# A change to a kernel

A Trainium2 kernel in raw Bass. Each change is traced through the code before it is run; then its result is given, and at the end why.

## The reference

~~~python
import numpy as np
import jax
import jax.numpy as jnp
def _softmax(x, axis=-1):
    return jax.nn.softmax(x, axis=axis)
def _gelu(x):
    return jax.nn.gelu(x, approximate=True)
def _silu(x):
    return jax.nn.silu(x)
def _sigmoid(x):
    return jax.nn.sigmoid(x)
def _layernorm(x, axis=-1, eps=1e-05):
    m = jnp.mean(x, axis=axis, keepdims=True)
    v = jnp.var(x, axis=axis, keepdims=True)
    return (x - m) / jnp.sqrt(v + eps)
def _scatter_add(tgt, idx, src, axis=0):
    return tgt.at[idx].add(src)
def _segment_sum(src, seg, n):
    return jax.ops.segment_sum(src, seg, n)
kernel_name = 'mk_cond_resid_d2_seqx_r4_bf2331'
def setup_inputs(seed: int=0):
    np.random.seed(seed)
    _w = jnp.asarray
    def _rec_inputs():
        import jax
        import jax.numpy as jnp
        _rk = jax.random.key(seed)
        x = 7.22e-05 + 1 * jax.random.normal(jax.random.fold_in(_rk, 1), (8, 256, 1024), jnp.float32)
        _lenS = 256 - jax.random.randint(jax.random.fold_in(_rk, 7), (8,), 0, max(1, 256 // 4) + 1, jnp.int32)
        _lenS2 = 256 - jax.random.randint(jax.random.fold_in(_rk, 8), (8,), 0, max(1, 256 // 4) + 1, jnp.int32)
        condB_coeff = 0.00219231 + 0.0100837 * jax.random.normal(jax.random.fold_in(_rk, 11), (8,), jnp.float32)
        itok_B_2_6 = jax.random.randint(jax.random.fold_in(_rk, 13), (8,), 2, 7, jnp.int32)
        _validS = jnp.arange(256)[None, :] < _lenS[:, None]
        _validS2 = jnp.arange(256)[None, :] < _lenS2[:, None]
        _causal = jnp.tril(jnp.ones((256, 256), dtype=bool))
        mask_Bx4096x4096_ik1 = jnp.where(jnp.ones((8, 1024, 1024), dtype=bool), 1, 0).astype(jnp.int32)
        return (x, condB_coeff, itok_B_2_6, mask_Bx4096x4096_ik1)
    x, condB_coeff, itok_B_2_6, mask_Bx4096x4096_ik1 = _rec_inputs()
    def _L0_cond_setup():
        import jax, jax.numpy as jnp
        import numpy as np
        B, S, D_IN, D_OUT = (4, 128, 1024, 1024)
        key = jax.random.key(seed)
        k1, k2, k3, k4, k5 = jax.random.split(key, 5)
        hidden_states = jax.random.normal(k1, (B, S, D_IN), dtype=jnp.float32)
        W = jax.random.normal(k2, (D_OUT, D_IN), dtype=jnp.float32) * 0.02
        b = jax.random.normal(k3, (D_OUT,), dtype=jnp.float32) * 0.02
        coeff = jax.random.normal(k4, (B,), dtype=jnp.float32) * 0.01
        mask = jax.random.randint(k5, (B, D_IN, D_OUT), 0, 2, dtype=jnp.int32)
        return {'hidden_states': hidden_states, 'W': W, 'b': b, 'coeff': coeff, 'mask': mask}
    _L0_cond_all = _L0_cond_setup()
    _L0_cond_in = {k: v for k, v in _L0_cond_all.items() if k in ('W', 'b')}
    del _L0_cond_all
    def _L1_cond_setup():
        import jax, jax.numpy as jnp
        import numpy as np
        B, N, H, F = (4, 128, 1024, 2752)
        L, R, RANK = (1, 16, 16)
        SCALE = 0.5
        key = jax.random.key(seed)
        ks = jax.random.split(key, 12)
        nrm = lambda k, shape, fan: jax.random.normal(k, shape, jnp.float32) * fan ** (-0.5)
        inp = {'x': jax.random.normal(ks[0], (B, N, H), jnp.float32), 'W_gate': nrm(ks[1], (F, H), H), 'W_up': nrm(ks[2], (F, H), H), 'W_down': nrm(ks[3], (H, F), F), 'A_gate': nrm(ks[4], (L, R, RANK, H), H), 'B_gate': nrm(ks[5], (L, R, F, RANK), RANK), 'A_up': nrm(ks[6], (L, R, RANK, H), H), 'B_up': nrm(ks[7], (L, R, F, RANK), RANK), 'A_down': nrm(ks[8], (L, R, RANK, F), F), 'B_down': nrm(ks[9], (L, R, H, RANK), RANK), 'lora_indices': jax.random.randint(ks[10], (B,), 0, R), 'layer_idx': 0}
        return inp
    _L1_cond_all = _L1_cond_setup()
    _L1_cond_in = {k: v for k, v in _L1_cond_all.items() if k in ('W_gate', 'W_up', 'W_down', 'A_gate', 'B_gate', 'A_up', 'B_up', 'A_down', 'B_down')}
    del _L1_cond_all
    return {'x': x, 'condB_coeff': condB_coeff, 'itok_B_2_6': itok_B_2_6, 'mask_Bx4096x4096_ik1': mask_Bx4096x4096_ik1, 'L0_cond_W': _L0_cond_in['W'], 'L0_cond_b': _L0_cond_in['b'], 'L1_cond_W_gate': _L1_cond_in['W_gate'], 'L1_cond_W_up': _L1_cond_in['W_up'], 'L1_cond_W_down': _L1_cond_in['W_down'], 'L1_cond_A_gate': _L1_cond_in['A_gate'], 'L1_cond_B_gate': _L1_cond_in['B_gate'], 'L1_cond_A_up': _L1_cond_in['A_up'], 'L1_cond_B_up': _L1_cond_in['B_up'], 'L1_cond_A_down': _L1_cond_in['A_down'], 'L1_cond_B_down': _L1_cond_in['B_down']}
def reference(x, condB_coeff, itok_B_2_6, mask_Bx4096x4096_ik1, L0_cond_W, L0_cond_b, L1_cond_W_gate, L1_cond_W_up, L1_cond_W_down, L1_cond_A_gate, L1_cond_B_gate, L1_cond_A_up, L1_cond_B_up, L1_cond_A_down, L1_cond_B_down):
    import jax
    import jax.numpy as jnp
    def _L0_cond_ref(hidden_states, W, b, coeff, mask):
        import jax, jax.numpy as jnp
        import numpy as np
        B, S, D_IN, D_OUT = (4, 128, 1024, 1024)
        output = jnp.einsum('bsi,oi->bso', hidden_states, W) + b
        sign = (2 * mask - 1).astype(hidden_states.dtype)
        diff = jnp.einsum('bsi,bio->bso', hidden_states, sign)
        return output + diff * coeff[:, None, None]
    def _L1_cond_ref(x, W_gate, W_up, W_down, A_gate, B_gate, A_up, B_up, A_down, B_down, lora_indices, layer_idx):
        import jax, jax.numpy as jnp
        import numpy as np
        B, N, H, F = (4, 128, 1024, 2752)
        L, R, RANK = (1, 16, 16)
        SCALE = 0.5
        def lora_add(base, inp, A, B):
            Ab = A[layer_idx][lora_indices]
            Bb = B[layer_idx][lora_indices]
            t = jnp.einsum('bri,bni->bnr', Ab, inp)
            return base + jnp.einsum('bor,bnr->bno', Bb, t) * SCALE
        gate = lora_add(jnp.einsum('bnh,fh->bnf', x, W_gate), x, A_gate, B_gate)
        up = lora_add(jnp.einsum('bnh,fh->bnf', x, W_up), x, A_up, B_up)
        act = jax.nn.silu(gate) * up
        down = lora_add(jnp.einsum('bnf,hf->bnh', act, W_down), act, A_down, B_down)
        return down
    x = x + _L0_cond_ref(x, L0_cond_W, L0_cond_b, condB_coeff, mask_Bx4096x4096_ik1)
    x = x + _L1_cond_ref(x, L1_cond_W_gate, L1_cond_W_up, L1_cond_W_down, L1_cond_A_gate, L1_cond_B_gate, L1_cond_A_up, L1_cond_B_up, L1_cond_A_down, L1_cond_B_down, itok_B_2_6, 0)
    return x
_drawn_inputs = setup_inputs
def setup_inputs(seed=0):
    import zlib
    import numpy as np
    out = dict(_drawn_inputs(seed))
    spreads = {}
    factors = {'L0_cond_b': 2.909}
    for name, (base, spread) in spreads.items():
        noise = np.random.default_rng([zlib.crc32(name.encode()), seed]).standard_normal(out[name].shape)
        drawn = base * np.exp(spread * noise) if base else spread * noise
        out[name] = jnp.asarray(drawn.astype(out[name].dtype))
    for name, factor in factors.items():
        out[name] = (out[name] * factor).astype(out[name].dtype)
    return out
~~~

## The kernel

This version passes the check below. Parts that the changes do not touch are left out, as marked.

~~~python
from contextlib import ExitStack
import numpy as np
import concourse.bass as bass
from concourse import mybir
P = 128
B, S, H, F, ADAPTERS, RANK = 8, 256, 1024, 2752, 16, 16
LORA_SCALE = 0.5
BLOCKS, HALVES = 2, 2
N = HALVES * S
HT = H // P
KQ = HT // 2
FT = -(-F // P)
HALF = F % P
PAIRS = F // P
KP = PAIRS // 2
SEGS, SEGK = 5, 2
HP = HT // 2
assert 2 * HALF == P and FT == PAIRS + 1 and SEGS * SEGK == KP
# ... lines 19 to 30 stand in the diff
OPERANDS = ["b11", "b21", "b22", "t2", "t1", "t3", "t4"]
MOVING = {"p1": "b11", "p5": "t1", "p6": "t2", "p3": "b22", "p7": "t3", "p2": "b21", "p4": "t4",
          "q1": "b11", "q2": "b21", "q3": "b22", "q4": "t2"}
STORED = {MOVING[u]: i for i, u in enumerate(PRODUCTS)}
KP_ENTRIES = ["b12", "b11", "t1", "b22", "b21", "t3", "t2", "t4"]
# ... lines 36 to 39 left out
def pe_order():
    order = [("s", m) for m in range(2 * len(first_stage_order()))]
    for s in range(BLOCKS):
        order += [("g", s, 0, "p1"), ("g", s, 0, "p2")] + [("ta", s, k) for k in range(KQ)]
        order += [("g", s, 0, "p5")] + [("ta", s, k) for k in range(KQ, HT)]
        order += [("g", s, 0, u) for u in FIRST_PRODUCTS[3:]]
        for f in range(1, PAIRS):
            order += [("g", s, f, u) for u in PRODUCTS[:4]] + [("td", s, f - 1)]
# ... lines 48 to 50 left out
        for seg in range(SEGS):
# ... lines 52 to 59 left out
class Plan:
    def __init__(self):
        order = pe_order()
        self.done = {key: i + 1 for i, key in enumerate(order)}
        self.items = [key for key in order if key[0] in ("g", "d", "l")]
        self.index = {key: n for n, key in enumerate(self.items)}
# ... lines 66 to 68 left out
    def next_cells(self, last, is_wide, ring):
        if not is_wide:
            return [(last + 1) % ring]
        first = (last + 2) // 2 * 2 % ring
        return [first, first + 1]
    def place_items(self):
        self.slot, self.slot_free = {}, {}
        cell_user, last = {}, -1
        for key in self.items:
# ... lines 78 to 89 left out
        for key in self.items:
# ... lines 91 to 121 left out
def build(nc, x, mask, coeff, w0, bias, wgu, wgu_half, wd, wd_left, a_gu, a_down, b_gu, b_down, idx, ident, own,
# ... lines 123 to 127 left out
    at, done, slot_of, entry = plan.index, plan.done, plan.slot, plan.entry
# ... lines 129 to 135 left out
    with ExitStack() as ctx:
        def sb(stack, name, shape, dt):
            return stack.enter_context(nc.sbuf_tensor(name, shape, dt))
        def sem(name):
            return ctx.enter_context(nc.semaphore(name))
# ... lines 141 to 144 left out
        bias_sb = sb(ctx, "bias_sb", [P, HT], f32)
# ... lines 146 to 152 left out
        with ExitStack() as first:
            xs = [sb(first, f"xs{s}", [P, HT * 2, 2 * N], f32r) for s in range(BLOCKS)]
            m_raw = sb(first, "m_raw", [P, M_RING, H], f32)
            m_hi = sb(first, "m_hi", [P, S_RING, H], f32r)
            m_lo = sb(first, "m_lo", [P, S_RING, H], f32r)
            w_in = sb(first, "w_in", [P, 2, H], f32)
            x_in = sb(first, "x_in", [P, XIN_RING, N], f32)
            x1_out = sb(first, "x1_out", [P, X1_RING, N], f32)
# ... lines 161 to 164 left out
        with ExitStack() as ring:
# ... lines 166 to 168 left out
            with ExitStack() as gate:
# ... lines 170 to 175 left out
                p1c = sb(gate, "p1c", [P, N], f32)
                p5c = sb(gate, "p5c", [P, N], f32)
                u2c = sb(gate, "u2c", [P, N], f32)
                g1 = sb(gate, "g1", [P, N], f32)
# ... lines 180 to 203 left out
        ps = [ctx.enter_context(nc.psum_tensor(f"ps{i}", [P, N], f32)) for i in range(8)]
# ... lines 205 to 222 left out
        pe_done = sem("pe_done")
        coeff_in, ident_in, late_in, idx_in = sem("coeff_in"), sem("ident_in"), sem("late_in"), sem("idx_in")
        coeffs_ready = sem("coeffs_ready")
        x0_loaded, x_loaded = sems("x0_loaded", 2 * HT), sems("x_loaded", XIN_RING)
        xh_ready, xl_ready = sem("xh_ready"), sem("xl_ready")
        w_loaded, w_ident = sems("w_loaded", 2), sem("w_ident")
        m_loaded = sems("m_loaded", M_RING)
        sign_ready, m_ready, m_hi_ready, m_lo_ready = sem("sign_ready"), sem("m_ready"), sem("m_hi_ready"), sem("m_lo_ready")
        x1_made = sem("x1_made")
        x1_stored = sems("x1_stored", X1_RING)
        fx_loaded = sems("fx_loaded", FX_RING)
        form_t, form_h, form_l = sem("form_t"), sem("form_h"), sem("form_l")
        raw_loaded = sems("raw_loaded", D_RAW)
        s_made, hi_ready, lo_ready = sem("s_made"), sem("hi_ready"), sem("lo_ready")
        a_loaded, ad_loaded, b_loaded = sem("a_loaded"), sem("ad_loaded"), sems("b_loaded", 2)
        lw_h, lw_l = sem("lw_h"), sem("lw_l")
        bw_h, bw_l = sem("bw_h"), sem("bw_l")
        ta_low, ta_sum, ta_own, t_hi, t_top = (sem(n) for n in ("ta_low", "ta_sum", "ta_own", "t_hi", "t_top"))
        t_ready, t_neg_ready = sem("t_ready"), sem("t_neg_ready")
        copied, c_made, silu_made, a_made = sem("copied"), sem("c_made"), sem("silu_made"), sem("a_made")
        tm, ot_h, ot_l = sem("tm"), sem("ot_h"), sem("ot_l")
        ot_stored = sems("ot_stored", OT_RING)
        a21_h, a21_l = sem("a21_h"), sem("a21_l")
        td_low, td_sum, td_pick, td_hi, td_ready = (sem(n) for n in ("td_low", "td_sum", "td_pick", "td_hi", "td_ready"))
# ... lines 247 to 265 stand in the diff
        stored, slot_user = [0] * OT_RING, {}
        for s in range(BLOCKS):
            names = [(s, kp, n) for kp in range(KP) for n in KP_ENTRIES] + [(s, KP, "b12"), (s, KP, "b11")]
            for i, e in enumerate(names):
                slot = (i + 1) % OT_RING
                ot_index[e], ot_slot[e], ot_before[e] = len(ot_index), slot, slot_user.get(slot)
                slot_user[slot] = e
                ot_turn[e] = stored[slot]
                stored[slot] += e[1] < KP and e[2] != "b12"
# ... lines 275 to 279 left out
        def left_bank(h, half):
            return ps[(0, 6, 3)[h % 3] + half]
# ... lines 282 to 306 left out
        def lw_use(key):
            _, s, i = key
# ... lines 309 to 322 left out
        def _(sp):
# ... lines 324 to 419 left out
        def _(pool):
# ... lines 421 to 426 left out
            def load_a_gu(adapter):
                for b in range(4):
                    src = a_gu[ds(adapter[b], 1), :, :].rearrange("a p (m n) -> (a p) m n", m=2)
                    dst = a_in[:, :, :].rearrange("p (h m b) n -> p h m b n", m=2, b=HALVES)[:, b // 2, :, b % 2, :]
# ... lines 431 to 515 left out
        def _(act):
            def copy(o, i):
                return nc.scalar.activation(o, i, ACT.Copy)
            def sign(m):
                s, o, b = chunks[m]
                act.wait_ge(m_loaded[m % M_RING], 16 * (m // M_RING + 1))
                nc.scalar.activation(m_raw[:, m % M_RING, :], m_raw_i[:, m % M_RING, :], ACT.Identity,
                                     bias=ncoeff[:, 4 * s + b:4 * s + b + 1], scale=coeff2[:, 4 * s + b:4 * s + b + 1]
                                     ).then_inc(sign_ready, 1)
            def matrix_hi(m):
                act.wait_ge(m_ready, m + 1)
                if m >= S_RING:
                    act.wait_ge(pe_done, done["s", m - S_RING])
                copy(m_hi[:, m % S_RING, :], m_raw[:, m % M_RING, :]).then_inc(m_hi_ready, 1)
            def x_hi(j):
# ... lines 531 to 538 left out
                    act.wait_ge(x_loaded[n % XIN_RING], 16 * (n // XIN_RING + 1))
                    src = x_in[:, n % XIN_RING, :]
                copy(xs[s][:, 2 * k, h * N:(h + 1) * N], src).then_inc(xh_ready, 1)
            def finish_x1(q):
                s, o, h = tiles1[q]
# ... lines 544 to 550 stand in the diff
                    act.wait_ge(form_t, form_t_count(s, name, k))
                else:
                    n = fx_index[s, (name, k)]
                    act.wait_ge(fx_loaded[n % FX_RING], 16 * (n // FX_RING + 1))
                copy(op_b[:, op_at(name, k, 0), :], fx_ap(s, (name, k))).then_inc(form_h, 1)
            def lora_a(key):
                _, s, i = key
                use = lw_use(key)
                if use >= LW_RING:
                    act.wait_ge(pe_done, done[lw_keys[use - LW_RING]])
                r = use % LW_RING * HALVES
                if key[0] == "ta":
                    act.wait_ge(a_loaded, 16 * 4 * (s + 1))
                    dst = lw[:, r:r + 2, 0:2 * R2].rearrange("p h (m r) -> p h m r", r=RANK)
                    src = a_in[:, :, i * RANK:(i + 1) * RANK].rearrange("p (h m) r -> p h m r", h=HALVES)
                    copy(dst, src).then_inc(lw_h, 1)
                else:
                    act.wait_ge(ad_loaded, 16 * 4 * (s + 1))
                    dst = lw[:, r:r + 2, :].rearrange("p h (b q r) -> p (h b) q r", q=4, r=RANK)
                    src = ad_in[:, :, i * RANK:(i + 1) * RANK]
                    copy(dst[:, :, 0, :], src)
                    copy(dst[:, :, 1, :], src).then_inc(lw_h, 1)
# ... lines 573 to 580 left out
            def prep(key):
                if plan.slot_free[key]:
                    act.wait_ge(pe_done, plan.slot_free[key])
                if key[0] == "l":
                    _, s, h = key
# ... lines 586 to 602 left out
                copy(slot_ap(hi, key), src).then_inc(hi_ready, 1)
            def operand_hi(e, src):
                if ot_before[e]:
                    s, kp, name = ot_before[e]
                    if kp == KP:
                        act.wait_ge(pe_done, last_left(s))
                    elif name in TD_TILE:
                        act.wait_ge(pe_done, done["td", s, 2 * kp + TD_TILE[name]])
                    if ot_turn[e]:
                        act.wait_ge(ot_stored[ot_slot[e]], 16 * ot_turn[e])
                copy(ot[:, 2 * ot_slot[e], :], src).then_inc(ot_h, 1)
            def form_t_gu(s):
                act.wait_ge(pe_done, done["ta", s, HT - 1])
                for n, half in enumerate((1, 0)):
                    low, t = ((u2, a32[:, 0, :]), (g1, g2))[n]
                    copy(low[0:2 * R2, :], ps[6 + half][2 * R2:4 * R2, :]).then_inc(ta_low, 1)
                    act.wait_ge(ta_own, 2 * (2 * s + n + 1))
                    for dst, r in ((t_gate[half], 0), (t_up[half], R2)):
                        copy(dst[R2:2 * R2, :], t[r:r + R2, :]).then_inc(t_hi, 1)
                act.wait_ge(t_ready, 4 * s + 2)
                nc.scalar.activation(t_neg[:, :], t_up[1][:, :], ACT.Copy, scale=-1.0).then_inc(t_neg_ready, 1)
            def store(s, hp, u):
                row, half = {"p3": (0, 1), "p7": (1, 1), "p2": (0, 0), "p4": (1, 0)}[u]
# ... lines 626 to 631 stand in the diff
                    n = HALVES * s + half
                    if n:
                        act.wait_ge(td_ready, 2 * n)
                    for b in range(2):
                        r, cols = 2 * DR * b, slice(b * S, (b + 1) * S)
                        nc.scalar.activation(td_w[r:r + DR, 0, cols], ps[6 + half][r + DR:r + 2 * DR, cols], ACT.Copy,
                                             scale=LORA_SCALE).then_inc(td_low, 1)
                    act.wait_ge(td_sum, 2 * (n + 1))
                    copy(td_h[:, :], td_w[0:DR, 1, :]).then_inc(td_hi, 1)
            def evict(key):
# ... lines 642 to 653 stand in the diff
                    elif u == "p1" and f % 2:
                        act.wait_ge(tm, tm_count(s, f // 2, "t1"))
                        operand_hi((s, f // 2, "t1"), t_sum[:, :])
                    if u == "q1":
                        lora_a(("td", s, PAIRS - 1))
                elif u == "p5":
                    if f:
                        act.wait_ge(c_made, c_count(s, f - 1, "c22"))
                    copy(p5c[:, :], ps[3 * (f % 2) + 1][:, :]).then_inc(copied, 1)
                    if f:
                        lora_a(("td", s, f - 1))
                elif u == "p6":
                    copy(u2c[:, :], ps[3 * (f % 2)][:, :]).then_inc(copied, 1)
                elif u == "p3":
                    act.wait_ge(c_made, c_count(s, f, "c12"))
                    nc.scalar.activation(g2[:, :], g2[:, :], ACT.Silu).then_inc(silu_made, 1)
                elif u == "p7":
                    if f > 1 and f % 2 == 0:
                        for name, src in (("t2", t_sum[:, :]), ("t4", a32[:, 0, :])):
# ... lines 673 to 680 stand in the diff
                    act.wait_ge(a_made, a_count(s, f, 0))
                    operand_hi((s, f // 2, ("b11", "b21")[f % 2]), a32[:, 0, :])
                    lora_b(s, f + 1)
                if u in ("q2", "q4"):
                    half = int(u == "q4")
                    gate, silu = ((g1, u2), (g2, p5c))[half]
                    act.wait_ge(c_made, c_count(s, f, ("c11", "c12")[half]))
                    nc.scalar.activation(silu[HALF:P, :], gate[0:HALF, :], ACT.Silu).then_inc(silu_made, 1)
                    act.wait_ge(a_made, a_count(s, f, half))
                    copy(act21[0:HALF, half * N:(half + 1) * N], a32[0:HALF, 0, :])
                    copy(act_t[0:HALF, half * N:(half + 1) * N], a32[0:HALF, 0, :]).then_inc(a21_h, 1)
                    if u == "q2":
                        lora_a(("td", s, PAIRS))
            act.wait_ge(coeffs_ready, 1)
            nc.scalar.activation(silu_warm[:, :], coeff_sb[:, 0:1], ACT.Silu)
# ... lines 696 to 726 left out
            for key in plan.items:
                if key[0] == "g" and key[2:] == (0, "p1"):
# ... lines 729 to 733 left out
                        form_hi(s, "b11", k)
                    for k in range(2):
                        lora_a(("ta", s, k))
                    for k in range(KQ):
# ... lines 738 to 743 stand in the diff
                if key[0] == "g" and key[2:] == (0, "p1"):
                    for k in range(KQ):
                        form_hi(s, "t1", k)
                if key[0] == "g" and key[2:] == (0, "p2"):
# ... lines 748 to 754 left out
                if key[0] == "g" and key[2:] == (0, "p5"):
                    form_t_gu(s)
                if key[0] == "d" and key[2:] == (0, 0, "p7"):
                    form_t_down(key[1])
                if key[0] == "d" and key[2] == SEGS - 1:
                    late = {"p1": ("p2", 1), "p5": ("p4", 1), "p7": ("p3", 0), "p4": ("p7", 0)}.get(key[4])
# ... lines 761 to 768 left out
        def _(dve):
            def sub(o, a, b):
                return nc.vector.tensor_tensor(o, a, b, ALU.subtract)
            def add(o, a, b):
                return nc.vector.tensor_tensor(o, a, b, ALU.add)
# ... lines 774 to 788 left out
            def x_lo(j):
# ... lines 790 to 792 left out
                cols = slice(h * N, (h + 1) * N)
                sub(xs[s][:, 2 * k + 1, cols], src, xs[s][:, 2 * k, cols]).then_inc(xl_ready, 1)
            def form_make(s, name, k):
# ... lines 796 to 800 left out
                if name == "t1":
                    loaded("t1b")
                    end = sub(own_ap, own_ap, fx_ap(s, ("t1b", k)))
                elif name == "t3":
                    loaded("b22")
                    end = sub(own_ap, fx_ap(s, ("b22", k)), own_ap)
                elif name == "t2":
                    dve.wait_ge(form_t, form_t_count(s, "t3", k))
                    end = add(own_ap, fx_ap(s, ("t3", k)), own_ap)
                else:
                    dve.wait_ge(form_t, form_t_count(s, "t2", k))
                    end = sub(own_ap, own_ap, fx_ap(s, ("t2", k)))
# ... lines 813 to 817 left out
            def lora_a(key):
                _, s, i = key
# ... lines 820 to 838 left out
            def make_first(g):
                if g[0] == "l":
                    return
                first = "sum" if g[0] == "g" and g[2] == PAIRS else "s1"
# ... lines 843 to 879 left out
            def operand_lo(e, src):
                dve.wait_ge(ot_h, ot_index[e] + 1)
                slot = 2 * ot_slot[e]
                sub(ot[:, slot + 1, :], src, ot[:, slot, :]).then_inc(ot_l, 1)
            def form_t_gu(s):
                for n, half in enumerate((1, 0)):
# ... lines 886 to 890 left out
                    for b in range(2):
                        cols = slice(b * S, (b + 1) * S)
# ... lines 893 to 899 left out
            def form_t_down(s):
                for half in range(HALVES):
                    n = HALVES * s + half
                    dve.wait_ge(td_low, 2 * (n + 1))
                    for b in range(2):
                        r, cols = 2 * DR * b, slice(b * S, (b + 1) * S)
# ... lines 906 to 917 left out
            def evict(key):
                _, s, f, u = key
                x_ps, y_ps, z_ps = ps[3 * (f % 2)], ps[3 * (f % 2) + 1], ps[3 * (f % 2) + 2]
# ... lines 921 to 929 left out
                elif u == "p3":
                    dve.wait_ge(pe_done, done[key])
                    dve.wait_ge(copied, copy_count(s, f, "p6"))
                    if f:
                        dve.wait_ge(a_made, a_count(s, f - 1, 0))
                    else:
                        dve.wait_ge(t_ready, 4 * (s + 1))
                    add(g2[:, :], u2c[:, :], y_ps[:, :]).then_inc(c_made, 1)
                elif u == "p7":
                    dve.wait_ge(pe_done, done[key])
                    dve.wait_ge(copied, copy_count(s, f, "p5"))
                    add(u2[:, :], x_ps[:, :], p5c[:, :]).then_inc(c_made, 1)
                    dve.wait_ge(silu_made, silu_count(s, f, 1))
                    dve.wait_ge(c_made, c_count(s, f, "c22"))
                    if f > 1 and f % 2 == 0:
                        dve.wait_ge(ot_l, ot_index[s, kp - 1, "t3"] + 1)
                    mult(odd_or_even(f), g2[:, :], u2[:, :]).then_inc(a_made, 1)
                    if f > 1 and f % 2 == 0:
# ... lines 948 to 961 stand in the diff
                        dve.wait_ge(ot_l, ot_index[s, kp - 1, "t4"] + 1)
                    mult(a32[:, 0, :], g1[:, :], x_ps[:, :]).then_inc(a_made, 1)
                    operand_lo((s, kp, ("b11", "b21")[f % 2]), a32[:, 0, :])
                    dve.wait_ge(a_made, a_count(s, f, 0))
# ... lines 966 to 971 left out
                    elif f < PAIRS - 1:
                        sub(t_sum[:, :], a32[:, 1, :], a32[:, 0, :]).then_inc(tm, 1)
                    lora_b(s, f + 1)
                if u in ("q2", "q4"):
                    half = int(u == "q4")
                    gate, silu, first, second = ((g1, u2, p1c, z_ps), (g2, p5c, p1c, y_ps))[half]
                    dve.wait_ge(pe_done, done[key])
                    dve.wait_ge(copied, copy_count(s, f, "p1"))
                    add(gate[:, :], first[:, :], second[:, :]).then_inc(c_made, 1)
                    dve.wait_ge(c_made, c_count(s, f, ("c11", "c12")[half]))
                    dve.wait_ge(silu_made, silu_count(s, f, half))
                    mult(a32[0:HALF, 0, :], silu[HALF:P, :], gate[HALF:P, :]).then_inc(a_made, 1)
                    dve.wait_ge(a_made, a_count(s, f, half))
                    dve.wait_ge(a21_h, HALVES * s + half + 1)
                    cols = slice(half * N, (half + 1) * N)
                    sub(act21[HALF:P, cols], a32[0:HALF, 0, :], act21[0:HALF, cols]).then_inc(a21_l, 1)
                    if u == "q2":
                        lora_a(("td", s, PAIRS))
            def add_down(key):
                _, s, seg, hp, u = key
# ... lines 992 to 1005 stand in the diff
            def add_left(key):
                _, s, h = key
                dve.wait_ge(pe_done, done[key])
                for half in range(HALVES):
                    dst = acc[:, h, half * N:(half + 1) * N]
                    if h == 0 and half == 0:
                        dve.wait_ge(d_added, d_count(s, 0, HP - 1, "p4"))
                    add(dst, dst, left_bank(h, half)[:, :]).then_inc(left_added, 1)
# ... lines 1014 to 1047 left out
            for key in plan.items:
                if key[0] == "g" and key[2:] == (0, "p1"):
# ... lines 1050 to 1053 left out
                        lora_a(("ta", s, k))
                    for k in range(KQ):
                        form_lo(s, "b21", k)
                    if s:
                        for h in range(HT):
# ... lines 1059 to 1066 stand in the diff
                    prep(plan.items[ready])
                    ready += 1
                if key[0] == "g" and key[2:] == (0, "p1"):
                    form_make(s, "t1", 0)
                    for k in range(1, KQ):
# ... lines 1072 to 1074 left out
                if key[0] == "g" and key[2:] == (0, "p2"):
# ... lines 1076 to 1084 left out
                if key[0] == "g" and key[2:] == (0, "p5"):
                    form_t_gu(s)
                if key[0] == "d" and key[2:] == (0, 0, "p7"):
                    form_t_down(key[1])
        @block.tensor
        def _(pe):
            mm = nc.tensor.matmul
            def mm_new(dst, weight, v, start=False, stop=False):
                return mm(dst, weight, v, start=start, stop=stop)
            def mm_on(dst, weight, v, start=False, stop=False):
                return mm(dst, weight, v, start=False, stop=stop, skip_group_check=True)
# ... lines 1096 to 1118 stand in the diff
                if f > 1:
                    if u in ("p1", "q1"):
# ... lines 1121 to 1129 stand in the diff
                elif u == "p7":
                    pe.wait_ge(copied, copy_count(s, f, "p6"))
                elif u == "p4":
                    pe.wait_ge(c_made, c_count(s, f, "c22"))
                pe.wait_ge(lo_ready, at[key] + 1)
                high, low, name = slot_ap(hi, key), slot_ap(lo, key), MOVING[u]
                loras = {"p3": [(y_ps, b_w[:, 2, :], t_gate[1])], "p7": [(x_ps, b_w[:, 3, :], t_up[1])],
                         "p2": [(z_ps, b_w[:, 0, :], t_gate[0])] if f else [],
                         "p4": [(x_ps, b_w[:, 1, :], t_up[0]), (x_ps, b_w[:, 3, :], t_neg)],
                         "q2": [(z_ps, b_w[:, 0, :], t_gate[0]), (z_ps, b_w[:, 1, :], t_up[0])],
                         "q4": [(y_ps, b_w[:, 2, :], t_gate[1]), (y_ps, b_w[:, 3, :], t_up[1])]}.get(u, [])
                if u == "p4" and f == 0:
                    loras.append((z_ps, b_w[:, 0, :], t_gate[0]))
                for k in range(KQ):
                    if f == 0:
                        pe.wait_ge(form_l, form_count(s, name, k))
                    w, i = slice(k * P, (k + 1) * P), op_at(name, k, 0)
# ... lines 1147 to 1158 left out
                    end = mm_to(dst[:, :], low[:, w], op_b[:, i, :], stop=k == KQ - 1)
                end.then_inc(pe_done, 1)
            def a_gate_up(s, k):
# ... lines 1162 to 1167 left out
                for half in range(HALVES):
                    tiles = [op_at(n, k % KQ, low) for n in names[half] for low in range(2)]
                    for i in tiles:
                        end = mm(ps[6 + half][:, :], lw_ap(("ta", s, k), half), op_b[:, i, :],
                                 start=k == 0 and i == tiles[0], stop=k == HT - 1 and i == tiles[-1])
                end.then_inc(pe_done, 1)
            def a_down_act(s, f):
# ... lines 1175 to 1178 left out
                if f == PAIRS:
                    pe.wait_ge(a21_l, HALVES * (s + 1))
                    for half in range(HALVES):
                        end = mm(ps[6 + half][:, :], lw_ap(key, half), act21[:, half * N:(half + 1) * N],
                                 start=False, stop=True)
                    end.then_inc(pe_done, 1)
# ... lines 1185 to 1187 left out
                for half, name in enumerate((top, low)):
                    slot = 2 * ot_slot[s, f // 2, name]
                    for i in (slot, slot + 1):
                        end = mm(ps[6 + half][:, :], lw_ap(key, half), ot[:, i, :], start=f == 0 and i == slot,
                                 stop=False)
                end.then_inc(pe_done, 1)
            def down(s, seg, hp, u):
                key = ("d", s, seg, hp, u)
# ... lines 1196 to 1217 stand in the diff
                high, low, name = slot_ap(hi, key), slot_ap(lo, key), MOVING[u]
                for kp in range(SEGK):
                    if hp == 0:
                        pe.wait_ge(opd_loaded[opd_sem(seg, name, kp)], 16 * opd_turn(s, seg))
                    w, i = slice(kp * P, (kp + 1) * P), opd_at(seg, name, kp, 0)
                    mm_to(dst[:, :], high[:, w], op_d[:, i, :], start=first and kp == 0)
                    mm_to(dst[:, :], high[:, w], op_d[:, i + 1, :])
                    end = mm_to(dst[:, :], low[:, w], op_d[:, i, :], stop=kp == SEGK - 1)
                end.then_inc(pe_done, 1)
            def left(s, h):
                key = ("l", s, h)
                if h == 0:
                    pe.wait_ge(d_added, d_count(s, 0, HP - 2, "p4"))
                elif h == 1:
                    pe.wait_ge(td_sum, 2 * HALVES * (s + 1))
                elif h == 2:
                    pe.wait_ge(d_added, d_count(s, 0, HP - 1, "p4"))
# ... lines 1235 to 1238 left out
                for half in range(HALVES):
                    dst, i = left_bank(h, half), 2 * ot_slot[s, KP, ("b11", "b12")[half]]
# ... lines 1241 to 1246 left out
                    for b in range(2):
                        cols, v = slice(half * N + b * S, half * N + (b + 1) * S), 2 * half + b
                        end = mm(dst[:, b * S:(b + 1) * S], low[:, v * P:(v + 1) * P], act_t[:, cols], start=False,
# ... lines 1250 to 1258 left out
    def pad_f(a, axis, before=0):
        zeros = np.zeros_like(np.take(a, range(HALF), axis))
        full, half = np.split(a, [F - HALF], axis)
# ... lines 1262 to 1304 left out
~~~

## The check

Each version is built for the chip and then run in the instruction-level simulator with its race detector on. The run must end, and the outputs must be finite and agree with the reference within bounds. A version can fail by a data race, a semaphore race, a deadlock, NaN or inf, wrong values, a read of memory that it has not written, or a refusal by the build. The simulator fills memory that was never written with NaN and refuses most reads of bytes that still belong to an earlier tile. The race detector takes semaphore waits and drains, with what follows from them, as order. Queue order serves between TensorE's matmuls and transposes, except in the row-tile case below; on another engine it does not order a compute instruction's write after an earlier compute instruction's read, whatever the distance. It also counts as data races, when nothing orders them, two engines on one PSUM bank and 32-partition quadrant, reads included; two matmuls from different row tiles of one tiling mode into one bank and quadrant; and two Pool instructions in which different Q7 cores both read or both write the same 16 partitions, the cores being counted from each operand's start partition. A wait on an engine's compute instruction covers its earlier compute instructions. Most reads of SBUF or PSUM bytes last written under another tensor's name are refused, padding included.

## Change 1, to the kernel above

~~~diff
--- before.py
+++ after.py
@@ -19,12 +19,13 @@
 R2 = HALVES * RANK
 TR = 3 * R2
 DR = 2 * RANK
-S_RING, M_RING = 4, 6
+S_RING, M_RING, S_BANKS = 4, 6, 6
 G_RING, D_RING = 4, 8
 D_RAW = 14
 OT_RING, FX_RING, LW_RING, X1_RING, XIN_RING = 3, 6, 2, 3, 2
 PRODUCTS = ["p1", "p5", "p6", "p3", "p7", "p2", "p4"]
 FIRST_PRODUCTS = ["p1", "p2", "p5", "p6", "p3", "p7", "p4"]
+ADDED = ["p5", "p6", "p3", "p7", "p2", "p4"]
 FUSED = ["q1", "q2", "q3", "q4"]
 WEIGHT = {"p1": "a11", "p5": "s1", "p6": "s2", "p3": "s4", "p7": "s3", "p2": "a12", "p4": "a22",
           "q1": "a11", "q2": "a12", "q3": "sum", "q4": "neg"}
@@ -247,19 +248,20 @@
         opd_loaded = sems("opd_loaded", 28)
         acc_loaded, bd_loaded = sems("acc_loaded", HT), sem("bd_loaded")
         d_added, left_added, out_stored = sem("d_added"), sem("left_added"), sems("out_stored", HT)
+        d_seeded = sem("d_seeded")
         def pair_base(s, f, per, fused):
             return s * (PAIRS * per + fused) + per * f
         def c_count(s, f, name):
             if f == PAIRS:
-                return pair_base(s, f, 3, 2) + {"c11": 1, "c12": 2}[name]
-            return pair_base(s, f, 3, 2) + {"c12": 1, "c22": 2, "c11": 3}[name]
+                return pair_base(s, f, 2, 2) + {"c11": 1, "c12": 2}[name]
+            return pair_base(s, f, 2, 2) + {"c12": 1, "c22": 2}[name]
         def copy_count(s, f, name):
             return pair_base(s, f, 3, 1) + {"p1": 1, "p5": 2, "p6": 3}[name]
         def silu_count(s, f, half):
             return pair_base(s, f, 2, 2) + (1 + half if f == PAIRS else 2 - half)
         a_count = silu_count
         def d_count(s, seg, hp, u):
-            return ((s * SEGS + seg) * HP + hp) * 7 + PRODUCTS.index(u) + 1
+            return ((s * SEGS + seg) * HP + hp) * len(ADDED) + ADDED.index(u) + 1
         def left_count(s, h, half):
             return (s * HT + h) * HALVES + half + 1
         ot_index, ot_slot, ot_before, ot_turn = {}, {}, {}, {}
@@ -544,7 +546,7 @@
                 act.wait_ge(pe_done, done["s", 2 * q + 1])
                 if q >= X1_RING:
                     act.wait_ge(x1_stored[q % X1_RING], 16 * (q // X1_RING))
-                nc.scalar.activation(x1_out[:, q % X1_RING, :], ps[q % 4][:, :], ACT.Identity, bias=bias_sb[:, o:o + 1]
+                nc.scalar.activation(x1_out[:, q % X1_RING, :], ps[q % S_BANKS][:, :], ACT.Identity, bias=bias_sb[:, o:o + 1]
                                      ).then_inc(x1_made, 1)
             def form_hi(s, name, k):
                 if name in ("t1", "t3", "t2", "t4"):
@@ -626,6 +628,18 @@
                 h, cols = 2 * hp + row, slice(half * N, (half + 1) * N)
                 act.wait_ge(d_added, d_count(s, SEGS - 1, hp, u))
                 act.dma_start(out[s, h, :, cols], acc[:, h, cols]).then_inc(out_stored[h], 16)
+            def seed_down(key):
+                _, s, seg, hp, u = key
+                n = seg * HP + hp
+                g = s * SEGS * HP + n
+                act.wait_ge(pe_done, done[key])
+                if n == 0:
+                    act.wait_ge(silu_made, silu_count(s, PAIRS - 1, 0))
+                elif n == 1:
+                    act.wait_ge(c_made, c_count(s, PAIRS, "c11"))
+                else:
+                    act.wait_ge(d_added, (g - 2) * len(ADDED) + ADDED.index("p2") + 1)
+                copy(ps[3 * (g % 2) + 2][:, :], ps[3 * (g % 2)][:, :]).then_inc(d_seeded, 1)
             def form_t_down(s):
                 act.wait_ge(pe_done, done["td", s, PAIRS])
                 for half in range(HALVES):
@@ -642,12 +656,14 @@
                 _, s, f, u = key
                 act.wait_ge(pe_done, done[key])
                 if u == "p1" or u == "q1":
-                    if f:
-                        act.wait_ge(c_made, c_count(s, f - 1, "c11"))
-                    elif s:
+                    if u == "p1" and f > 1:
+                        act.wait_ge(silu_made, silu_count(s, f - 2, 0))
+                    elif u == "p1" and s:
+                        act.wait_ge(d_added, d_count(s - 1, SEGS - 1, HP - 1, "p4"))
+                    if f == 0 and s:
                         for h in range(HT):
                             act.wait_ge(out_stored[h], 32 * s)
-                    copy(p1c[:, :], ps[3 * (f % 2)][:, :]).then_inc(copied, 1)
+                    copy(p1c[:, :] if u == "q1" else ps[3 * (f % 2) + 2][:, :], ps[3 * (f % 2)][:, :]).then_inc(copied, 1)
                     if u == "p1" and f > 1 and f % 2 == 0:
                         act.wait_ge(tm, tm_count(s, f // 2 - 1, "t3"))
                         operand_hi((s, f // 2 - 1, "t3"), a32[:, 1, :])
@@ -673,8 +689,13 @@
                             act.wait_ge(tm, tm_count(s, f // 2 - 1, name))
                             operand_hi((s, f // 2 - 1, name), src)
                 elif u == ("p2" if f else "p4"):
-                    act.wait_ge(c_made, c_count(s, f, "c11"))
-                    nc.scalar.activation(g1[:, :], g1[:, :], ACT.Silu).then_inc(silu_made, 1)
+                    if f:
+                        act.wait_ge(a_made, a_count(s, f - 1, 0))
+                    else:
+                        act.wait_ge(t_ready, 4 * (s + 1))
+                    if u == "p4":
+                        act.wait_ge(pe_done, done["g", s, f, "p2"])
+                    nc.scalar.activation(g1[:, :], ps[3 * (f % 2) + 2][:, :], ACT.Silu).then_inc(silu_made, 1)
                     act.wait_ge(a_made, a_count(s, f, 1))
                     operand_hi((s, f // 2, ("b12", "b22")[f % 2]), odd_or_even(f))
                 if u == "p4":
@@ -738,6 +759,8 @@
                         form_hi(s, "b21", k)
                 if key[0] == "g":
                     evict(key)
+                elif key[0] == "d" and key[4] == "p1":
+                    seed_down(key)
                 while ready < len(plan.items) and plan.slot_free[plan.items[ready]] <= done[key]:
                     prep(plan.items[ready])
                     ready += 1
@@ -948,14 +971,10 @@
                         for name, src in (("t2", t_sum[:, :]), ("t4", a32[:, 0, :])):
                             operand_lo((s, kp - 1, name), src)
                 elif u == ("p2" if f else "p4"):
-                    dve.wait_ge(pe_done, done[key])
-                    dve.wait_ge(copied, copy_count(s, f, "p1"))
-                    add(g1[:, :], p1c[:, :], z_ps[:, :]).then_inc(c_made, 1)
                     operand_lo((s, kp, ("b12", "b22")[f % 2]), odd_or_even(f))
                 if u == "p4":
                     dve.wait_ge(pe_done, done[key])
                     dve.wait_ge(silu_made, silu_count(s, f, 0))
-                    dve.wait_ge(c_made, c_count(s, f, "c11"))
                     if f % 2:
                         dve.wait_ge(tm, tm_count(s, kp, "t1"))
                     elif f:
@@ -992,14 +1011,14 @@
                 g = (s * SEGS + seg) * HP + hp
                 x_ps, y_ps, z_ps = ps[3 * (g % 2)], ps[3 * (g % 2) + 1], ps[3 * (g % 2) + 2]
                 bank = {"p5": y_ps, "p3": y_ps, "p2": z_ps}.get(u, x_ps)
-                row, half = {"p1": (0, 0), "p5": (1, 1), "p6": (0, 1), "p3": (0, 1), "p7": (1, 1), "p2": (0, 0),
+                row, half = {"p5": (1, 1), "p6": (0, 1), "p3": (0, 1), "p7": (1, 1), "p2": (0, 0),
                              "p4": (1, 0)}[u]
-                if seg == 0 and u in ("p1", "p5"):
+                if seg == 0 and u in ("p5", "p6"):
                     dve.wait_ge(acc_loaded[2 * hp + row], 16 * (s + 1))
                 dve.wait_ge(pe_done, done[key])
                 if d_count(s, seg, hp, u) > 1:
                     dve.wait_ge(d_added, d_count(s, seg, hp, u) - 1)
-                if (seg, hp, u) == (1, 0, "p1"):
+                if (seg, hp, u) == (1, 0, "p5"):
                     dve.wait_ge(left_added, left_count(s, HT - 1, HALVES - 1))
                 dst = acc[:, 2 * hp + row, half * N:(half + 1) * N]
                 add(dst, dst, bank[:, :]).then_inc(d_added, 1)
@@ -1059,8 +1078,10 @@
                             dve.wait_ge(out_stored[h], 32 * s)
                 if key[0] == "g":
                     evict(key)
+                elif key[0] == "d" and key[4] != "p1":
+                    add_down(key)
                 elif key[0] == "d":
-                    add_down(key)
+                    pass
                 else:
                     add_left(key)
                 while ready < len(plan.items) and plan.slot_free[plan.items[ready]] <= done[key]:
@@ -1096,23 +1117,24 @@
             def stage0(m):
                 s, o, b = chunks[m]
                 q, slot = m // 2, m % S_RING
-                if m % 2 == 0 and q >= 4:
-                    pe.wait_ge(x1_made, q - 3)
+                if m % 2 == 0 and q >= S_BANKS:
+                    pe.wait_ge(x1_made, q - S_BANKS + 1)
                 pe.wait_ge(m_lo_ready, m + 1)
-                cols, dst = slice(b * S, (b + 1) * S), ps[q % 4][:, m % 2 * S:(m % 2 + 1) * S]
+                mm_to = mm_on if m % 2 else mm_new
+                cols, dst = slice(b * S, (b + 1) * S), ps[q % S_BANKS][:, m % 2 * S:(m % 2 + 1) * S]
                 for k in range(HT):
                     if o == 0 and b % 2 == 0:
                         pe.wait_ge(xl_ready, 2 * HT * s + HT * (b // 2) + k + 1)
                     w = slice(k * P, (k + 1) * P)
-                    mm(dst, m_hi[:, slot, w], xs[s][:, 2 * k, cols], start=k == 0, stop=False)
-                    mm(dst, m_hi[:, slot, w], xs[s][:, 2 * k + 1, cols], start=False, stop=False)
-                    end = mm(dst, m_lo[:, slot, w], xs[s][:, 2 * k, cols], start=False, stop=k == HT - 1)
+                    mm_to(dst, m_hi[:, slot, w], xs[s][:, 2 * k, cols], start=k == 0 and m % 2 == 0)
+                    mm_to(dst, m_hi[:, slot, w], xs[s][:, 2 * k + 1, cols])
+                    end = mm_to(dst, m_lo[:, slot, w], xs[s][:, 2 * k, cols], stop=k == HT - 1)
                 end.then_inc(pe_done, 1)
             def gate_up(s, f, u):
                 key = ("g", s, f, u)
                 x_ps, y_ps, z_ps = ps[3 * (f % 2)], ps[3 * (f % 2) + 1], ps[3 * (f % 2) + 2]
                 dst = {"p5": y_ps, "p3": y_ps, "p2": z_ps, "q2": z_ps, "q3": y_ps, "q4": y_ps}.get(u, x_ps)
-                first = u in ("p1", "p5", "p2", "q1", "q2", "q3")
+                first = u in ("p1", "p5", "q1", "q2", "q3")
                 mm_to = mm_new if first else mm_on
                 if u == "p1" and f == 0 and s:
                     pe.wait_ge(d_added, d_count(s - 1, SEGS - 1, HP - 1, "p4"))
@@ -1121,9 +1143,9 @@
                         pe.wait_ge(a_made, a_count(s, f - 2, 0))
                     elif u in ("p5", "q3"):
                         pe.wait_ge(c_made, c_count(s, f - 2, "c12"))
-                    elif u in ("p2", "q2"):
-                        pe.wait_ge(c_made, c_count(s, f - 2, "c11"))
-                if u == "p6":
+                    elif u == "q2":
+                        pe.wait_ge(silu_made, silu_count(s, f - 2, 0))
+                if u in ("p6", "p2"):
                     pe.wait_ge(copied, copy_count(s, f, "p1"))
                 elif u == "p3":
                     pe.wait_ge(copied, copy_count(s, f, "p5"))
@@ -1196,22 +1218,24 @@
                 g = (s * SEGS + seg) * HP + hp
                 x_ps, y_ps, z_ps = ps[3 * (g % 2)], ps[3 * (g % 2) + 1], ps[3 * (g % 2) + 2]
                 dst = {"p5": y_ps, "p3": y_ps, "p2": z_ps}.get(u, x_ps)
-                first = u in ("p1", "p5", "p2")
+                first = u in ("p1", "p5")
                 mm_to = mm_new if first else mm_on
-                if u in ("p6", "p3", "p7", "p4"):
-                    pe.wait_ge(d_added, d_count(s, seg, hp, {"p6": "p1", "p3": "p5", "p7": "p6", "p4": "p7"}[u]))
+                if u in ("p6", "p2"):
+                    pe.wait_ge(d_seeded, g + 1)
+                elif u in ("p3", "p7", "p4"):
+                    pe.wait_ge(d_added, d_count(s, seg, hp, {"p3": "p5", "p7": "p6", "p4": "p7"}[u]))
                 elif g % (SEGS * HP) > 1:
-                    reader = {"p1": "p4", "p5": "p3", "p2": "p2"}[u]
-                    pe.wait_ge(d_added, (g - 2) * 7 + PRODUCTS.index(reader) + 1)
+                    reader = {"p1": "p4", "p5": "p3"}[u]
+                    pe.wait_ge(d_added, (g - 2) * len(ADDED) + ADDED.index(reader) + 1)
                 elif g % (SEGS * HP) == 0:
                     if u == "p1":
                         pe.wait_ge(a_made, a_count(s, PAIRS - 1, 0))
                     else:
-                        pe.wait_ge(c_made, c_count(s, PAIRS - 1, {"p5": "c12", "p2": "c11"}[u]))
+                        pe.wait_ge(c_made, c_count(s, PAIRS - 1, "c12"))
                 elif u == "p1":
                     pe.wait_ge(copied, copy_count(s, PAIRS, "p1"))
                 else:
-                    pe.wait_ge(c_made, c_count(s, PAIRS, {"p5": "c12", "p2": "c11"}[u]))
+                    pe.wait_ge(c_made, c_count(s, PAIRS, "c12"))
                 if (seg, hp, u) == (1, 0, "p1"):
                     pe.wait_ge(left_added, left_count(s, HT - 2, HALVES - 1))
                 pe.wait_ge(lo_ready, at[key] + 1)
~~~

### Trace

1. The hunks in order.
 - Constants: `S_BANKS = 6`, and `ADDED`, which is PRODUCTS without p1.
 - Counts: new semaphore `d_seeded`; c_made goes to 2 per pair; d_added to 6 per (seg, hp).
 - `finish_x1`: reads `ps[q % 6]`.
 - ACT `seed_down`: copies x bank to z bank in the down stage.
 - ACT evict p1: copies to the z bank, with new waits; q1 still writes `p1c`.
 - ACT silu: reads z directly and writes g1. ACT loop: calls seed_down.
 - DVE: the g1 add and its waits go; `add_down` skips p1; the acc_loaded and left_added waits move.
 - PE stage0: six banks, odd chunks through `mm_on`. `gate_up` and `down`: p2 no longer starts a group, and its waits change.

2. Does p2 add onto the ACT copy? The Trainium skill (PSUM) says ACT writes leave has_written alone, and a matmul without first_mm adds only where the bit is set. z banks are ps[2] and ps[5]. Stage0 has 32 tiles, so q=2,8,..,26 use ps[2] and q=5,..,29 use ps[5]. For each q the even chunk starts at k=0, clearing the bank's bits and setting columns 0..255. The odd chunk has `start` dropped by `mm_on`, finds its bits clear, overwrites at k=0, then adds, and leaves columns 256..511 set. All 512 columns over 128 partitions end set. With the old start on odd chunks the left half would have ended clear. Values of x1 stay right.

3. Does anything clear z bits later? q2 (f=21, ps[5]) starts with full-width matmuls, so the bits end set again. `left_bank` gives 0,1,6,7,3,4 only; the LoRA banks are 6,7. p4's z LoRA at f=0 is an addition by its place in an `mm_on` product; the exact emission is in lines left out. The seed is therefore kept everywhere.

4. Stage0 bank reuse: q=6 waits x1_made ≥ 1, which is q=0's read; q=31 waits 26, the read of q=25. Correct. When gate products enter ps[0..5], is the last ACT read ordered? PE p1 waits form_l, which follows form_h of b11. Those copies are in ACT's key loop, issued after stage0's reads, and a wait on an engine's compute instruction covers its earlier compute instructions. ACT's z write waits pe_done for p1, so its own old reads are covered too.

5. Gate z bank. At f≥2 ACT writes z after `silu_made(s, f-2, 0)`, the last reader there. f=2: f-2=0, base 0, half 0 gives 2, which is p4's silu. f=20 waits for f=18. For s=1, f=0 and 1, it waits for block 0's final d_added p4, which follows every DVE z read and every seed. PE p2 waits copied p1, which follows the copy. q2 at f=21 waits silu of f=19, also ps[5].
 x bank: p6 waits copied p1 as before.

6. Gate g1. Silu writes it. Prior reader is DVE's product at f-1, waited through `a_made(s, f-1, 0)`; at f=0 the form_t_gu users are covered by `t_ready 4*(s+1)`. At f>0 z is complete at p2, LoRA included; at f=0 it is complete at p4, where silu now sits. pe_done of p4 also covers p2.

7. Counts. c_made per pair now comes from p3 (1) and p7 (2); the tail has q2 (1), q4 (2). f=20: c22 is 42; q2 makes 43, q4 44; block 1 starts at 44 = 21*2+2. Printed c11 uses are all at f=PAIRS. Lines left out cannot be checked for others.

8. Removed DVE waits. `c11` at p4 also ordered DVE's write of a32[:,0] behind DVE's earlier reads. Is that lost? In p7, `dve.wait_ge(c_made, c_count(s, f, "c22"))` follows every read of f-1. The read after it, the t4 split for even f, is met by the ot_l t4 wait. For odd f a tm t1 wait stands in addition. Nothing reads a32[:,0] outside these in the printed lines.

9. ACT's dropped wait c11 of f-1 protected p1c. p1c is written now only at q1; the readers q2 and q4 of block 0 precede block 0's final d_added, which ACT waited for at block 1's start. q2 reads it after copied p1 of PAIRS. The name is written before its first read.

10. Down stage. g=0: ACT waits pe_done p1, silu of f=20 (ps[2]), copies ps[0] to ps[2], d_seeded=1. PE p6 and p2 wait 1. g=1: z is ps[5], last read by q2's add, waited through c11. g=2: waits d_added ≥ 0*6+4+1=5, which is p2 of g=0. g=39: 37*6+5=227, p2 of g=37. PE p2 at g waits d_seeded g+1, so the DVE reader is covered too.
 PE p5 at g=2 waits index 3+... ADDED.index("p3") is 2, so 3: p5, p6, p3. Right. p1 waits p4: 6.

11. Values: formerly acc row 0 half 0 gained p1 and p2 separately; now z = p1+p2 is added once. x still builds p1+p6, +p7, +p4. First DVE touch is p5 for row 1 and p6 for row 0; both wait acc_loaded. The left_added wait moves to (1,0,p5), now the first DVE addition there.

12. Deadlock? ACT now blocks on pe_done of down p1. DVE had the same blocking with the same prep loop, so operands are prepared just as far ahead. At (0,0,p7) ACT waits for td PAIRS; DVE already stalled there on td_low, and PE's p6 of g=1 formerly depended on DVE, so no new cycle arises. Late stores come after the seed and wait for d_added that DVE reaches alone: p2 of the earlier hp needs only products before this p1. Block 1's first ACT copy waits the same d_added that PE p1 waits.

13. Legality: ACT reads one PSUM bank and writes another in fp32, allowed. The two banks differ from those PE (y) and DVE touch then.

14. Forecast: the riskiest access is p2 accumulating onto ACT-written ps[2] and ps[5]; the six-bank stage0 with a startless odd half closes it, and copied/d_seeded order it. No fault is found in printed lines; only unseen lines leave doubt. The version should pass.

Verdict before the run: it passes the check (chance of passing: 83 in 100).

### Result

The version passed the check. It also gave the right result on a Trainium2 chip.

## Why change 1 passed

A near version gave wrong values:

~~~text
output 0 (8, 256, 1024): relative error 9.739e-02 (under 2e-2 is asked for); farthest at (0, 249, 527): -6.330104827880859 for -12.511202812194824
~~~

From that version to this one:

~~~diff
--- before.py
+++ after.py
@@ -1121,4 +1121,5 @@
                     pe.wait_ge(x1_made, q - S_BANKS + 1)
                 pe.wait_ge(m_lo_ready, m + 1)
+                mm_to = mm_on if m % 2 else mm_new
                 cols, dst = slice(b * S, (b + 1) * S), ps[q % S_BANKS][:, m % 2 * S:(m % 2 + 1) * S]
                 for k in range(HT):
@@ -1126,7 +1127,7 @@
                         pe.wait_ge(xl_ready, 2 * HT * s + HT * (b // 2) + k + 1)
                     w = slice(k * P, (k + 1) * P)
-                    mm(dst, m_hi[:, slot, w], xs[s][:, 2 * k, cols], start=k == 0, stop=False)
-                    mm(dst, m_hi[:, slot, w], xs[s][:, 2 * k + 1, cols], start=False, stop=False)
-                    end = mm(dst, m_lo[:, slot, w], xs[s][:, 2 * k, cols], start=False, stop=k == HT - 1)
+                    mm_to(dst, m_hi[:, slot, w], xs[s][:, 2 * k, cols], start=k == 0 and m % 2 == 0)
+                    mm_to(dst, m_hi[:, slot, w], xs[s][:, 2 * k + 1, cols])
+                    end = mm_to(dst, m_lo[:, slot, w], xs[s][:, 2 * k, cols], stop=k == HT - 1)
                 end.then_inc(pe_done, 1)
             def gate_up(s, f, u):
~~~

The easiest place to break is p2 adding onto the seed that ACT copied into `ps[3 * (f % 2) + 2]`. The PSUM page of the Trainium skill decides it: ACT writes leave `has_written` alone, a start clears the whole bank's bits on the 32-partition quadrants it writes (here all four), and a matmul without a start adds only where a bit is set.

Stage 0 leaves the state the first seeds meet. `mm_to = mm_on if m % 2 else mm_new`, with `start=k == 0 and m % 2 == 0`, clears each bank once per tile. The even chunk sets columns 0 to 255; the odd one finds its own clear, overwrites, and sets 256 to 511. The last tiles in ps[2] and ps[5], q=26 and q=29, leave all bits set.

The near version started the odd chunk too, so columns 0 to 255 ended clear. Its first p2 in each bank, f=0 and f=1 of block 0, overwrote p1's seed there and set the bits again. Those columns of z are batch 0, where the message puts the farthest element; that only batch 0 was wrong is likely, not shown. The kernel before the change started p2 afresh and added `p1c` on DVE, so clear bits did no harm. The seed copies themselves are ordered by `copied` and `d_seeded`.

The trace in hindsight. The forecast was right. Step 2 decided it: it derived that with the old start "the left half would have ended clear", which is the near version's fault. Step 3 carried the set bits onward.
Step 8 is false in "Nothing reads a32[:,0] outside these": at q2 and q4 `copy(act21[0:HALF, half * N:(half + 1) * N], a32[0:HALF, 0, :])`, the `act_t` copy and DVE's `sub` read it as well.
Step 3's LoRA emission, step 4's place of the stage 0 reads in ACT's stream, and step 12's prep and late stores lean on left-out lines. The pass shows no wrong value, reported race or deadlock from them in the simulator; the chip run shows a right result.

To carry over. When a matmul that used to start a group is made to add onto an ACT-written PSUM seed, trace which columns' written-bits the bank's previous users leave set, including an earlier stage that fills one bank by two partial-width groups.
